# A change to a kernel

A Trainium2 kernel in Tile. Each change is traced through the code before it is run; then its result is given, and at the end why.

## The reference

~~~python
import numpy as np
import jax
import jax.numpy as jnp
def _softmax(x, axis=-1):
    return jax.nn.softmax(x, axis=axis)
def _gelu(x):
    return jax.nn.gelu(x, approximate=True)
def _silu(x):
    return jax.nn.silu(x)
def _sigmoid(x):
    return jax.nn.sigmoid(x)
def _layernorm(x, axis=-1, eps=1e-05):
    m = jnp.mean(x, axis=axis, keepdims=True)
    v = jnp.var(x, axis=axis, keepdims=True)
    return (x - m) / jnp.sqrt(v + eps)
def _scatter_add(tgt, idx, src, axis=0):
    return tgt.at[idx].add(src)
def _segment_sum(src, seg, n):
    return jax.ops.segment_sum(src, seg, n)
kernel_name = 'mk_seq_preln_d1_jaxref_r8_f7b0b5'
def setup_inputs(seed: int=0):
    np.random.seed(seed)
    _w = jnp.asarray
    def _L0_attn_setup():
        import jax, jax.numpy as jnp
        import numpy as np
        import math
        DIM, NHEAD, WINDOW = (128, 16, 128)
        DK = DIM // NHEAD
        key = jax.random.key(seed)
        k1, k2, k3 = jax.random.split(key, 3)
        x = jax.random.normal(k1, (4, 256, DIM), dtype=jnp.float32)
        w_qkv = jax.random.normal(k2, (3 * DIM, DIM), dtype=jnp.float32) * (1.0 / math.sqrt(DIM))
        w_proj = jax.random.normal(k3, (DIM, DIM), dtype=jnp.float32) * (1.0 / math.sqrt(DIM))
        return {'x': x, 'w_qkv': w_qkv, 'w_proj': w_proj}
    _L0_attn_in = _L0_attn_setup()
    def _L0_ffn_setup():
        import jax, jax.numpy as jnp
        import numpy as np
        TOPK = 8
        BN_EPS = 1e-05
        key = jax.random.key(seed)
        ks = jax.random.split(key, 5)
        b, n, d = (2, 128, 128)
        h, nk, kd = (8, 32, 128)
        ne = nk * nk
        scale = 0.02
        return {'inputs': jax.random.normal(ks[0], (b, n, d), jnp.float32), 'gamma': jnp.ones((d,), jnp.float32), 'beta': jnp.zeros((d,), jnp.float32), 'w_q': jax.random.normal(ks[1], (2 * h * kd, d), jnp.float32) * scale, 'keys': jax.random.normal(ks[2], (h, nk, 2, kd), jnp.float32) * scale, 'key_in': jax.random.normal(ks[3], (ne, d), jnp.float32) * scale, 'key_out': jax.random.normal(ks[4], (ne, d), jnp.float32) * scale}
    _L0_ffn_in = _L0_ffn_setup()
    _d = {'L0_attn_x': _L0_attn_in['x'], 'L0_attn_w_qkv': _L0_attn_in['w_qkv'], 'L0_attn_w_proj': _L0_attn_in['w_proj'], 'L0_ffn_gamma': _L0_ffn_in['gamma'], 'L0_ffn_beta': _L0_ffn_in['beta'], 'L0_ffn_w_q': _L0_ffn_in['w_q'], 'L0_ffn_keys': _L0_ffn_in['keys'], 'L0_ffn_key_in': _L0_ffn_in['key_in'], 'L0_ffn_key_out': _L0_ffn_in['key_out']}
    _x0 = _d['L0_attn_x']
    _d['L0_attn_x'] = jax.random.normal(jax.random.fold_in(jax.random.key(seed), 1), (16, 512, 128), dtype=_x0.dtype)
    del _x0
    return _d
def reference(L0_attn_x, L0_attn_w_qkv, L0_attn_w_proj, L0_ffn_gamma, L0_ffn_beta, L0_ffn_w_q, L0_ffn_keys, L0_ffn_key_in, L0_ffn_key_out):
    def _L0_attn_ref(x, w_qkv, w_proj):
        import jax, jax.numpy as jnp
        import numpy as np
        import math
        DIM, NHEAD, WINDOW = (128, 16, 128)
        DK = DIM // NHEAD
        B, T, C = x.shape
        qkv = jnp.einsum('btc,oc->bto', x, w_qkv)
        q, k, v = jnp.split(qkv, 3, axis=-1)
        def heads(t):
            return t.reshape(B, T, NHEAD, DK).transpose(0, 2, 1, 3)
        q, k, v = (heads(q), heads(k), heads(v))
        attn = jnp.einsum('bhqd,bhkd->bhqk', q, k) / math.sqrt(DK)
        idx = jnp.arange(T)
        mask = jnp.abs(idx[None, :] - idx[:, None]) > WINDOW
        attn = jnp.where(mask[None, None], -1000000000.0, attn)
        p = jax.nn.softmax(attn, axis=-1)
        out = jnp.einsum('bhqk,bhkd->bhqd', p, v)
        out = out.transpose(0, 2, 1, 3).reshape(B, T, C)
        return jnp.einsum('btc,oc->bto', out, w_proj)
    def _L0_ffn_ref(inputs, gamma, beta, w_q, keys, key_in, key_out):
        import jax, jax.numpy as jnp
        import numpy as np
        TOPK = 8
        BN_EPS = 1e-05
        b, n, d = inputs.shape
        h, nk, _, kd = keys.shape
        k = TOPK
        x = inputs.reshape(b * n, d)
        mu = jnp.mean(x, axis=0)
        var = jnp.mean(jnp.square(x - mu), axis=0)
        xn = (x - mu) * jax.lax.rsqrt(var + BN_EPS) * gamma + beta
        q = (xn @ w_q.T).reshape(b, n, 2, h, kd).transpose(2, 0, 1, 3, 4)
        sim = jnp.einsum('pbnhd,hkpd->pbnhk', q, keys)
        s, i = jax.lax.top_k(sim, k)
        sx, sy = (s[0], s[1])
        ix, iy = (i[0], i[1])
        all_scores = (sx[..., :, None] + sy[..., None, :]).reshape(b, n, h, k * k)
        all_idx = (ix[..., :, None] * nk + iy[..., None, :]).reshape(b, n, h, k * k)
        scores, pk = jax.lax.top_k(all_scores, k)
        idx = jnp.take_along_axis(all_idx, pk, axis=-1)
        w_down = key_in[idx]
        w_up = key_out[idx]
        o = jnp.einsum('bnd,bnhkd->bnhk', inputs, w_down)
        o = jax.nn.gelu(o, approximate=False) * jax.nn.softmax(scores, axis=-1)
        return jnp.einsum('bnhk,bnhkd->bnd', o, w_up)
    x = L0_attn_x
    x = x + _L0_attn_ref(_layernorm(x, axis=-1), L0_attn_w_qkv, L0_attn_w_proj)
    x = x + _L0_ffn_ref(_layernorm(x, axis=-1), L0_ffn_gamma, L0_ffn_beta, L0_ffn_w_q, L0_ffn_keys, L0_ffn_key_in, L0_ffn_key_out)
    return x
_drawn_inputs = setup_inputs
def setup_inputs(seed=0):
    import zlib
    import numpy as np
    out = dict(_drawn_inputs(seed))
    spreads = {'L0_ffn_gamma': (1.0, 0.6), 'L0_ffn_beta': (0.0, 0.8)}
    factors = {'L0_ffn_w_q': 8.0, 'L0_ffn_keys': 8.0, 'L0_ffn_key_in': 8.0, 'L0_ffn_key_out': 8.0}
    for name, (base, spread) in spreads.items():
        noise = np.random.default_rng([zlib.crc32(name.encode()), seed]).standard_normal(out[name].shape)
        drawn = base * np.exp(spread * noise) if base else spread * noise
        out[name] = jnp.asarray(drawn.astype(out[name].dtype))
    for name, factor in factors.items():
        out[name] = (out[name] * factor).astype(out[name].dtype)
    return out
~~~

## The kernel

This version passes the check below.

~~~python
import math
from contextlib import ExitStack
from itertools import chain
import concourse.bass as bass
import concourse.tile as tile
from concourse import mybir
from concourse._compat import with_exitstack
from concourse.masks import make_identity
F32 = mybir.dt.float32
BF16 = mybir.dt.bfloat16
I32 = mybir.dt.int32
U32 = mybir.dt.uint32
U8 = mybir.dt.uint8
AF = mybir.ActivationFunctionType
ALU = mybir.AluOpType
AX = mybir.AxisListType
PSUM = bass.MemoryType.PSUM
P = 128
EPS = 1e-5
MASKED = 1e9
HIGHEST = 3.4028234663852886e38
LOWEST = -HIGHEST
def bc(ap, axis, n):
    ap = ap.unsqueeze(axis)
    shape = list(ap.shape)
    shape[axis] = n
    return ap.to_broadcast(shape)
def together(*steps):
    steps = list(steps)
    while steps:
        steps = [s for s in steps if next(s, steps) is not steps]
@with_exitstack
def kernel_body(
    ctx: ExitStack,
    tc: tile.TileContext,
    x: bass.AP,
    w_qkv: bass.AP,
    w_proj: bass.AP,
    gamma: bass.AP,
    beta: bass.AP,
    w_q: bass.AP,
    keys: bass.AP,
    key_in: bass.AP,
    key_out: bass.AP,
    out: bass.AP,
):
    nc = tc.nc
    B, T, D = x.shape
    NH = 16
    DK = D // NH
    NQ = T // P
    NG = NH // 4
    H, NK = keys.shape[0], keys.shape[1]
    NE = NK * NK
    NBLK = NE // P
    TOPK = 8
    CH = 4
    NCH = B // CH
    const = ctx.enter_context(tc.tile_pool(name="const", bufs=1))
    keep = ctx.enter_context(tc.tile_pool(name="keep", bufs=1))
    w_qkv_sb = const.tile([P, 3, D], F32, name="w_qkv_sb")
    nc.scalar.dma_start(w_qkv_sb, w_qkv.rearrange("(c o) d -> o c d", o=P))
    w_proj_sb = const.tile([P, D], F32, name="w_proj_sb")
    nc.scalar.dma_start(w_proj_sb, w_proj)
    xs = []
    for b in range(B):
        t = keep.tile([P, NQ, D], F32, name=f"x_{b}")
        nc.sync.dma_start(t, x[b].rearrange("(t p) d -> p t d", p=P))
        xs.append(t)
    ahead = ctx.enter_context(tc.tile_pool(name="ahead", bufs=2))
    gb = const.tile([P, 2], F32, name="gb")
    nc.scalar.dma_start(gb[:, 0:1], gamma.unsqueeze(1))
    nc.scalar.dma_start(gb[:, 1:2], beta.unsqueeze(1))
    NP, NC = P // 2, NE // (P // 2)
    key_out_sb = const.tile([P, NC, D], F32, name="key_out_sb")
    ident = const.tile([P, P], F32, name="ident")
    make_identity(nc, ident)
    ident_bf = const.tile([P, P], BF16, name="ident_bf")
    nc.vector.tensor_copy(ident_bf, ident)
    eps = const.tile([P, 1], F32, name="eps")
    nc.gpsimd.memset(eps, EPS)
    one = const.tile([P, 1], F32, name="one")
    nc.gpsimd.memset(one, 1.0)
    band_f = const.tile([P, 3, P], F32, name="band_f")
    nc.gpsimd.memset(band_f, 0.0)
    for i, sign in ((0, 1), (2, -1)):
        nc.gpsimd.affine_select(
            out=band_f[:, i], in_=band_f[:, i], compare_op=ALU.is_ge, fill=-MASKED,
            base=0, pattern=[[sign, P]], channel_multiplier=-sign,
        )
    band = const.tile([P, 3, P], BF16, name="band")
    nc.vector.tensor_copy(band, band_f)
    def counted(shape, pattern, dtype, name, base=0):
        t_i = const.tile([P] + shape, I32, name=f"{name}_i")
        nc.gpsimd.iota(t_i, pattern=pattern, base=base, channel_multiplier=0)
        if dtype == I32:
            return t_i
        t = const.tile([P] + shape, dtype, name=name)
        nc.vector.tensor_copy(t, t_i)
        return t
    nums_p = counted([NP], [[NC, NP]], F32, "nums_p")
    nums_c = counted([NC], [[1, NC]], F32, "nums_c")
    less_nums = const.tile([P, NP], BF16, name="less_nums")
    nc.vector.tensor_scalar_mul(less_nums, nums_p, -1.0)
    wqT = const.tile([P, D], F32, name="wqT")
    wkT = const.tile([P, D], F32, name="wkT")
    wvT = const.tile([P, D], F32, name="wvT")
    wprojT = const.tile([P, D], F32, name="wprojT")
    key_inT = const.tile([P, NC, NP], F32, name="key_inT")
    wsim = const.tile([P, H * 2 * NK], F32, name="wsim")
    xts = {}
    def load(b):
        xts[b] = ahead.tile([P, T], F32, tag="xt", name=f"xt_{b}")
        nc.sync.dma_start(xts[b], xT[b])
    far = ctx.enter_context(tc.tile_pool(name="far", bufs=1, space=bass.MemoryType.DRAM))
    xT = [far.tile([P, T], F32, name=f"xT_{b}") for b in range(B)]
    bn_st = keep.tile([P, B, 6], F32, name="bn_st")
    out_v = out.rearrange("b (t p) d -> b p t d", p=P)
    with ExitStack() as at:
        ln = at.enter_context(tc.tile_pool(name="ln", bufs=2))
        fix = at.enter_context(tc.tile_pool(name="fix", bufs=1))
        w2 = at.enter_context(tc.tile_pool(name="w2", bufs=2))
        w3 = at.enter_context(tc.tile_pool(name="w3", bufs=3))
        dr = at.enter_context(tc.tile_pool(name="dr", bufs=2, space=bass.MemoryType.DRAM))
        ps_s = at.enter_context(tc.tile_pool(name="ps_s", bufs=3, space=PSUM))
        ps_e = at.enter_context(tc.tile_pool(name="ps_e", bufs=3, space=PSUM))
        ps_o = at.enter_context(tc.tile_pool(name="ps_o", bufs=1, space=PSUM))
        ps_m = at.enter_context(tc.tile_pool(name="ps_m", bufs=1, space=PSUM))
        pw = at.enter_context(tc.tile_pool(name="pw", bufs=2))
        def mm(*args, **kw):
            tc.keep_in_program_order(nc.tensor.matmul(*args, **kw))
        def tr(out, in_, eye):
            tc.keep_in_program_order(nc.tensor.transpose(out, in_, eye))
        wt_ps = ps_e.tile([P, T], F32, tag="e", name="wt_ps")
        for c in range(3):
            tr(wt_ps[:, c * P : (c + 1) * P], w_qkv_sb[:, c], ident)
        tr(wt_ps[:, 3 * P :], w_proj_sb, ident)
        for c, w in enumerate((wqT, wkT, wvT, wprojT)):
            nc.vector.tensor_copy(w, wt_ps[:, c * P : (c + 1) * P])
        def weights_of_experts():
            for v in range(2):
                nc.sync.dma_start(
                    key_out_sb[v * NP : v * NP + NP], key_out.rearrange("(p c) d -> p c d", c=NC)
                )
            loads = [
                (f"key_in_{i}", key_in[4 * P * i : 4 * P * i + 4 * P].rearrange("(c p) d -> p c d", p=P))
                for i in range(2)
            ]
            loads.append(("keys", keys.rearrange("(c a) k p d -> (a k) c (p d)", c=2)))
            loads += [
                (f"w_q_{i}", w_q[4 * P * i : 4 * P * i + 4 * P].rearrange("(c k) d -> k c d", k=P))
                for i in range(4)
            ]
            raw = {}
            def fetch(i):
                if i < len(loads):
                    name, src = loads[i]
                    raw[i] = pw.tile([P, 4, D], F32, tag="raw", name=name)
                    dst = raw[i]
                    if name == "keys":
                        dst = dst.rearrange("q (c p) d -> q c (p d)", p=2)
                    nc.sync.dma_start(dst, src)
            fetch(0)
            fetch(1)
            yield
            yield
            yield
            keysT = fix.tile([P, 2, 2, P], F32, name="keysT")
            for i in range(len(loads)):
                w = raw.pop(i)
                ps = ps_m.tile([P, 4, P], F32, tag="m", name=f"prep_ps_{i}")
                if i < 3:
                    for c in range(4):
                        tr(ps[:, c], w[:, c], ident)
                else:
                    for c in range(4):
                        s, h = divmod(4 * (i - 3) + c, H)
                        mm(
                            ps[:, c, 0:NK], lhsT=w[:, c],
                            rhs=keysT[:, h // 4, s, (h % 4) * NK : (h % 4 + 1) * NK],
                            start=True, stop=True,
                        )
                if i < 2:
                    nc.scalar.copy(
                        key_inT[:, :, NP // 2 * i : NP // 2 * i + NP // 2],
                        ps.rearrange("d k (p c) -> d c (k p)", c=NC),
                    )
                elif i == 2:
                    nc.scalar.copy(keysT.rearrange("p c s k -> p (c s) k"), ps)
                else:
                    s, h = divmod(4 * (i - 3), H)
                    nc.scalar.copy(
                        wsim.rearrange("p (h s k) -> p h s k", s=2, k=NK)[:, h : h + 4, s],
                        ps[:, :, 0:NK],
                    )
                fetch(i + 2)
                yield
                yield
        VW = 32
        vaug = [fix.tile([P, NQ, NH, VW], F32, name=f"vaug_{i}") for i in range(3)]
        NR = 96
        zeros = fix.tile([P, T], BF16, name="zeros")
        nc.gpsimd.memset(zeros, 0.0)
        masked = fix.tile([P, 3 * P], BF16, name="masked")
        NU, NBUF = B * NG, 6
        qst = [fix.tile([P, 4, T], BF16, name=f"qst_{i}") for i in range(NBUF)]
        kst = [fix.tile([P, 4, T], BF16, name=f"kst_{i}") for i in range(NBUF)]
        def clear(i):
            nc.gpsimd.memset(qst[i].bitcast(F32), 0.0)
            nc.gpsimd.memset(kst[i].bitcast(I32), 0x3F803F80)
        clear(0)
        clear(1)
        pieced, attns, norms = {}, {}, {}
        tops, probs, outs = {}, {}, {}
        def ln_stats(bs, name, into):
            n = len(bs) * NQ
            mv = ln.tile([P, CH * NQ, 2], F32, tag=f"mv{name}", name=f"mv{name}_{bs[0]}", bufs=3)
            for i in range(n):
                st = ln.tile([P, 6], F32, tag="st", name=f"st{name}_{bs[0]}_{i}", bufs=4)
                nc.vector.bn_stats(st, xs[bs[i // NQ]][:, i % NQ])
                nc.vector.bn_aggr(mv[:, i], st)
                if i % NQ == NQ - 1:
                    yield
            rstd = ln.tile([P, CH * NQ], F32, tag=f"rs{name}", name=f"rs{name}_{bs[0]}", bufs=3)
            nc.scalar.activation(rstd[:, 0:n], mv[:, 0:n, 1], AF.Sqrt, bias=eps)
            nc.vector.reciprocal(rstd[:, 0:n], rstd[:, 0:n])
            for i, b in enumerate(bs):
                into[b] = mv[:, i * NQ : i * NQ + NQ], rstd[:, i * NQ : i * NQ + NQ]
            yield
        def normalised_T(b, mv, rstd, dst, tag):
            xn = w2.tile([P, NQ, D], F32, tag="xn", name=f"{tag}_{b}")
            for t in range(NQ):
                nc.gpsimd.tensor_scalar(
                    xn[:, t], xs[b][:, t], mv[:, t, 0:1], rstd[:, t : t + 1],
                    ALU.subtract, ALU.mult,
                )
                if t % 2:
                    yield
            ps = ps_m.tile([P, NQ, P], F32, tag="m", name=f"{tag}_ps_{b}")
            for t in range(NQ):
                tr(ps[:, t], xn[:, t], ident)
            nc.scalar.copy(dst, ps.rearrange("p t q -> p (t q)"))
            yield
        def pieces(full, dst, n):
            rest = w2.tile([P, T], F32, tag="rest", name=f"rest_{n}")
            nc.gpsimd.tensor_copy(dst[:, 0], full)
            yield
            nc.gpsimd.tensor_tensor(rest, full, dst[:, 0], ALU.subtract)
            yield
            nc.gpsimd.tensor_copy(dst[:, 1], rest)
            yield
            nc.gpsimd.tensor_tensor(dst[:, 2], rest, dst[:, 1], ALU.subtract)
            yield
        def prepare(b):
            xnT = w2.tile([P, T], F32, tag="xnT", name=f"xnT_{b}")
            yield from normalised_T(b, *norms.pop(b), xnT, "xn")
            for what, w in (("q", wqT), ("k", wkT)):
                ps = ps_m.tile([P, T], F32, tag="m", name=f"{what}_ps_{b}")
                mm(ps, lhsT=w, rhs=xnT, start=True, stop=True)
                full = w2.tile([P, T], F32, tag="full", name=f"{what}f_{b}")
                nc.scalar.mul(full, ps, 1.0 / math.sqrt(DK) if what == "q" else 1.0)
                yield
                pc = w2.tile([P, 3, T], BF16, tag="pc", name=f"{what}p_{b}")
                yield from pieces(full, pc, f"{what}_{b}")
                via = dr.tile([3, P, T], BF16, tag=f"{what}v", name=f"{what}v_{b}")
                nc.sync.dma_start(via.rearrange("s c t -> c s t"), pc)
                pieced[what, b] = via
            va = vaug[b % 3]
            if b < 3:
                nc.gpsimd.memset(va, 0.0)
                nc.gpsimd.memset(va[:, :, :, DK : DK + 1], 1.0)
            v_ps = ps_m.tile([P, NQ, NH, DK], F32, tag="m", name=f"v_ps_{b}")
            for t in range(NQ):
                mm(
                    v_ps[:, t].rearrange("p h k -> p (h k)"),
                    lhsT=xnT[:, t * P : (t + 1) * P], rhs=wvT, start=True, stop=True,
                )
            nc.scalar.copy(va[:, :, :, 0:DK], v_ps)
            yield
        def lay(n):
            b, g = divmod(n, NG)
            if 2 <= n < NBUF:
                clear(n)
            for what, st in (("q", qst[n % NBUF]), ("k", kst[n % NBUF])):
                src = pieced[what, b].rearrange("s (h d) t -> s d h t", d=DK)
                for i in range(3):
                    for j in range(3):
                        r = (3 * i + j) * DK
                        nc.sync.dma_start(
                            st[r : r + DK], src[i if what == "q" else j, :, 4 * g : 4 * g + 4]
                        )
            nc.sync.dma_start(qst[n % NBUF][NR : NR + 3], bc(zeros[0:3], 1, 4))
        def near(t):
            return [u for u in (t - 1, t, t + 1) if 0 <= u < NQ]
        def greatest(n, t):
            q, k = qst[n % NBUF], kst[n % NBUF]
            if t == 0:
                tops[n] = w2.tile([P, NQ, 4], F32, tag="mx", name=f"mx_{n}")
            us = near(t)
            k0, w = us[0] * P, len(us) * P
            from_u = P if t == 0 else 0
            for h in range(4):
                s_ps = ps_s.tile([P, 3, P], F32, tag="s", name=f"s_ps_{n}_{t}_{h}")
                s = s_ps.rearrange("p u k -> p (u k)")[:, 0:w]
                mm(
                    s, lhsT=q[:, h, t * P : (t + 1) * P], rhs=k[:, h, k0 : k0 + w],
                    start=True, stop=True,
                )
                nc.vector.tensor_tensor_reduce(
                    masked[:, 0:w], s, band.rearrange("p u k -> p (u k)")[:, from_u : from_u + w],
                    1.0, LOWEST, ALU.add, ALU.max, tops[n][:, t, h : h + 1],
                )
                yield
        def greatest_pieces(n):
            top = tops.pop(n)
            mp = w2.tile([P, NQ, 3, 4], BF16, tag="mp", name=f"mp_{n}")
            rest = w2.tile([P, NQ, 4], F32, tag="mr", name=f"mr_{n}")
            nc.gpsimd.tensor_scalar_mul(rest, top, -1.0)
            nc.gpsimd.tensor_copy(mp[:, :, 0], rest)
            nc.gpsimd.tensor_tensor(rest, rest, mp[:, :, 0], ALU.subtract)
            nc.gpsimd.tensor_copy(mp[:, :, 1], rest)
            nc.gpsimd.tensor_tensor(mp[:, :, 2], rest, mp[:, :, 1], ALU.subtract)
            tops[n] = mp
        def greatest_rows(n):
            mp = tops.pop(n)
            mT_ps = ps_m.tile([12, NQ, P], BF16, tag="m", name=f"mT_ps_{n}")
            for t in range(NQ):
                tr(mT_ps[:, t], mp[:, t].rearrange("p s h -> p (s h)"), ident_bf)
            mT = w2.tile([12, T], BF16, tag="mT", name=f"mT_{n}")
            nc.scalar.copy(mT, mT_ps.rearrange("r t q -> r (t q)"))
            for i in range(3):
                nc.sync.dma_start(qst[n % NBUF][NR + i : NR + i + 1], mT[4 * i : 4 * i + 4])
        def exponentials(n, u):
            q, k = qst[n % NBUF], kst[n % NBUF]
            ts = near(u)
            q0, w = ts[0] * P, len(ts) * P
            pT = w3.tile([P, 4, 3 * P], F32, tag="pT", name=f"pT_{n}_{u}")
            for h in range(4):
                e_ps = ps_e.tile([P, T], F32, tag="e", name=f"e_ps_{n}_{u}_{h}")
                mm(
                    e_ps[:, 0:w], lhsT=k[:, h, u * P : (u + 1) * P], rhs=q[:, h, q0 : q0 + w],
                    start=True, stop=True,
                )
                nc.scalar.activation(pT[:, h, 0:w], e_ps[:, 0:w], AF.Exp)
                if h % 2:
                    yield
            for t in ts:
                if t != u:
                    side = pT[:, :, (t - ts[0]) * P : (t - ts[0] + 1) * P]
                    sign = 1 if t < u else -1
                    nc.gpsimd.affine_select(
                        out=side, in_=side, compare_op=ALU.is_ge, fill=0.0, base=0,
                        pattern=[[0, 4], [sign, P]], channel_multiplier=-sign,
                    )
            probs[n, u] = pT
        def weigh(n, u):
            b, g = divmod(n, NG)
            ts = near(u)
            q0, w = ts[0] * P, len(ts) * P
            pT = probs.pop((n, u))
            if u == 0:
                outs[n] = ps_o.tile([P, T], F32, tag="o", name=f"o_ps_{n}")
            for j in range(4):
                mm(
                    outs[n][32 * j : 32 * j + 32, q0 : q0 + w], lhsT=vaug[b % 3][:, u, 4 * g + j],
                    rhs=pT[:, j, 0:w], start=u == 0, stop=u == NQ - 1, skip_group_check=True,
                )
            if u == NQ - 1:
                oT = w2.tile([P, T], F32, tag="oT", name=f"oT_{n}")
                nc.scalar.copy(oT, outs[n])
                outs[n] = oT
        def divide(n):
            b, g = divmod(n, NG)
            oT = outs.pop(n)
            if g == 0:
                attns[b] = w2.tile([P, NQ, NH, DK], F32, tag="attn", name=f"attn_{b}")
            t_ps = ps_m.tile([P, NQ, 4, VW], F32, tag="m", name=f"t_ps_{n}")
            for t in range(NQ):
                tr(t_ps[:, t].rearrange("p j k -> p (j k)"), oT[:, t * P : (t + 1) * P], ident)
            rec = w2.tile([P, NQ, 4], F32, tag="rec", name=f"rec_{n}")
            nc.vector.reciprocal(rec, t_ps[:, :, :, DK])
            nc.vector.tensor_tensor(
                attns[b][:, :, 4 * g : 4 * g + 4], t_ps[:, :, :, 0:DK], bc(rec, 3, DK), ALU.mult
            )
        def project(b):
            attn = attns.pop(b)
            a_ps = ps_m.tile([P, NQ, P], F32, tag="m", name=f"a_ps_{b}")
            for t in range(NQ):
                tr(a_ps[:, t], attn[:, t].rearrange("p h k -> p (h k)"), ident)
            aT = w2.tile([P, T], F32, tag="aT", name=f"aT_{b}")
            nc.scalar.copy(aT, a_ps.rearrange("p t q -> p (t q)"))
            yield
            y_ps = ps_m.tile([P, NQ, D], F32, tag="m", name=f"y_ps_{b}")
            for t in range(NQ):
                mm(y_ps[:, t], lhsT=aT[:, t * P : (t + 1) * P], rhs=wprojT, start=True, stop=True)
            nc.vector.tensor_add(xs[b], y_ps, xs[b])
        def second_norm(bs):
            into = {}
            yield from ln_stats(bs, "b", into)
            for b in bs:
                t = w2.tile([P, T], F32, tag="xiT", name=f"xiT_{b}")
                yield from normalised_T(b, *into[b], t, "xi")
                nc.vector.bn_stats(bn_st[:, b], t)
                nc.sync.dma_start(xT[b], t)
        AHEAD, LAID, LATE = 2, 4, 2
        for _ in ln_stats([0], "a", norms):
            pass
        preparing, beside, ending = iter(()), iter(()), iter(())
        for s in range(-2 * NG * NQ, (NU + 1) * NQ):
            n, u = divmod(s, NQ)
            b, g = divmod(n, NG)
            if g == u == 0 and b + 2 < B:
                preparing = prepare(b + 2)
            if g == u == 0 and b == -2:
                beside = chain(ln_stats([1], "a", norms), ln_stats([2, 3], "a", norms))
            if g == 2 and u == 0 and b == 0:
                beside = chain(beside, weights_of_experts())
            if u == 0 and g == 1 and b >= 0 and b % CH == 1 and b // CH + 1 < NCH:
                c = b // CH + 1
                beside = chain(beside, ln_stats(range(c * CH, c * CH + CH), "a", norms))
            if u == 0 and g == 2 and b % CH == 0 and b >= CH:
                beside = chain(beside, second_norm(range(b - CH, b)))
            if u == 0 and g == 1 and b == B - 1:
                beside = chain(beside, second_norm(range(B - CH, B - 1)))
                load(0)
                load(1)
            tops_of = greatest(n + AHEAD, u) if 0 <= n + AHEAD < NU else iter(())
            probs_of = exponentials(n, u) if 0 <= n < NU else iter(())
            next(tops_of, None)
            next(probs_of, None)
            next(tops_of, None)
            if 0 <= s - LATE < NU * NQ:
                weigh(*divmod(s - LATE, NQ))
            together(tops_of, probs_of)
            if u == 0 and 0 <= n + AHEAD - 1 < NU:
                greatest_pieces(n + AHEAD - 1)
            if u == 1 and 0 <= n + AHEAD - 1 < NU:
                greatest_rows(n + AHEAD - 1)
            if u == 2 and 0 <= n - 1 < NU:
                divide(n - 1)
                if n % NG == 0:
                    ending = project(n // NG - 1)
            elif u != 1:
                next(ending, None)
            next(preparing, None)
            if g == NG - 1 and u == NQ - 1:
                for _ in preparing:
                    pass
            next(beside, None)
            if u == NQ - 1 and 0 <= n + LAID < NU:
                lay(n + LAID)
        for _ in ending:
            pass
        for _ in chain(beside, second_norm([B - 1])):
            pass
    bn_mv = const.tile([P, 2], F32, name="bn_mv")
    nc.vector.bn_aggr(bn_mv, bn_st.rearrange("p b s -> p (b s)"))
    bn_a = const.tile([P, 1], F32, name="bn_a")
    nc.scalar.activation(bn_a, bn_mv[:, 1:2], AF.Sqrt, bias=eps)
    nc.vector.reciprocal(bn_a, bn_a)
    nc.vector.tensor_mul(bn_a, bn_a, gb[:, 0:1])
    b2 = ctx.enter_context(tc.tile_pool(name="b2", bufs=2))
    fix = ctx.enter_context(tc.tile_pool(name="fix_cols", bufs=1))
    ps_w = ctx.enter_context(tc.tile_pool(name="ps_w", bufs=2, space=PSUM))
    ps_u = ctx.enter_context(tc.tile_pool(name="ps_u", bufs=1, space=PSUM))
    ps_x = ctx.enter_context(tc.tile_pool(name="ps_x", bufs=3, space=PSUM))
    ps_t = ctx.enter_context(tc.tile_pool(name="ps_t", bufs=1, space=PSUM))
    HK = H * TOPK
    HT, QT = P // 2, P // 4
    NM = QT // 2
    HM = NM // 2
    halves = [slice(v * HT, v * HT + HT) for v in range(2)]
    class InOrder:
        def __init__(self, engine):
            self.engine = engine
        def __getattr__(self, name):
            op = getattr(self.engine, name)
            return lambda *args, **kw: tc.keep_in_program_order(op(*args, **kw))
    pe, dve, act, pool = (InOrder(e) for e in (nc.tensor, nc.vector, nc.scalar, nc.gpsimd))
    cols = []
    for m in range(2):
        col = fix.tile([P, 2, NM, 2, NC], F32, name=f"cols_{m}")
        pool.memset(col, 0.0)
        cols.append(col)
    xbs, downs, gels, gs, ups, outs_T = {}, {}, {}, {}, {}, {}
    sims, tops, cands, idxs, bytes_of, steps_of = {}, {}, {}, {}, {}, {}
    bests, ws, shares, places, shifts, words, nums, turned = {}, {}, {}, {}, {}, {}, {}, {}
    mines, rows, weights = {}, {}, {}
    def scale(b):
        xb = b2.tile([P, T], F32, tag="xb", name=f"xb_{b}")
        dve.tensor_scalar(xb, xts[b], bn_mv[:, 0:1], bn_a, ALU.subtract, ALU.mult)
        act.activation(xb, xb, AF.Identity, bias=gb[:, 1:2])
        xbs[b] = xb
    def down(b, k):
        if k == 0:
            gels[b] = b2.tile([P, NC, NQ, 2, QT], F32, tag="gel", name=f"gel_{b}")
        xt_v = xts[b].rearrange("d (t s v n) -> d v t s n", s=2, v=2, n=QT)
        d_ps = ps_x.tile([P, 2, NQ, 2, QT], F32, tag="x", name=f"dn_ps_{b}_{k}")
        for i in range(2):
            for v in range(2):
                pe.matmul(
                    d_ps[halves[v], i], lhsT=key_inT[:, 2 * k + i], rhs=xt_v[:, v],
                    start=i == 0, stop=i == 1, skip_group_check=True,
                )
        downs[b, k] = d_ps
    def gelu(b, k):
        act.activation(gels[b][:, 2 * k : 2 * k + 2], downs.pop((b, k)), AF.Gelu)
    def score(j):
        b, t = divmod(j, NQ)
        sims[j] = ps_x.tile([P, 2 * H, NK], F32, tag="x", name=f"sim_ps_{j}")
        pe.matmul(
            sims[j].rearrange("p c k -> p (c k)"), lhsT=xbs[b][:, t * P : (t + 1) * P], rhs=wsim,
            start=True, stop=True,
        )
    def take_scores(j):
        sim = b2.tile([P, 2 * H, NK], F32, tag="sim", name=f"sim_{j}")
        act.copy(sim, sims[j])
        sims[j] = sim
    def best_keys(j):
        top = b2.tile([P, H, 2, TOPK], F32, tag="top", name=f"top_{j}")
        tops[j] = top
        for c in range(2 * H):
            dve.max(top[:, c // 2, c % 2], sims[j][:, c])
            if c == 3:
                yield
    def sums_of_keys(j):
        cand = b2.tile([P, H, TOPK, TOPK], F32, tag="cand", name=f"cand_{j}")
        top = tops[j]
        pool.tensor_tensor(cand, bc(top[:, :, 0], 3, TOPK), bc(top[:, :, 1], 2, TOPK), ALU.add)
        cands[j] = cand
    def where_keys(j):
        idx = b2.tile([P, H, 2, TOPK], U32, tag="idx", name=f"idx_{j}")
        sim, top = sims.pop(j), tops.pop(j)
        for c in range(2 * H):
            dve.max_index(idx[:, c // 2, c % 2], top[:, c // 2, c % 2], sim[:, c])
        idxs[j] = idx
    def pack_keys(j):
        packed = b2.tile([P, H, 2, TOPK], U8, tag="packed", name=f"packed_{j}")
        act.copy(packed, idxs.pop(j))
        words_of = packed.rearrange("p h s k -> p (h s k)").bitcast(I32)
        words_of = words_of.rearrange("p (h s u) -> p s h u", h=H, s=2)
        step = b2.tile([P, 2, H], I32, tag="step", name=f"step_{j}")
        pool.tensor_tensor(step, words_of[:, :, :, 1], words_of[:, :, :, 0], ALU.subtract)
        bytes_of[j], steps_of[j] = words_of, step
    def best_sums(j):
        best = b2.tile([P, H, TOPK], F32, tag="best", name=f"best_{j}")
        for h in range(H):
            dve.max(best[:, h], cands[j][:, h].rearrange("p a b -> p (a b)"))
        bests[j] = best
    def less_greatest(j):
        w = b2.tile([P, H, TOPK], F32, tag="w", name=f"w_{j}")
        pool.tensor_tensor(w, bests[j], bc(bests[j][:, :, 0], 2, TOPK), ALU.subtract)
        act.activation(w, w, AF.Exp)
        ws[j] = w
    def where_sums(j):
        place = b2.tile([P, H, TOPK], U32, tag="place", name=f"place_{j}")
        best, cand = bests.pop(j), cands.pop(j)
        for h in range(H):
            dve.max_index(place[:, h], best[:, h], cand[:, h].rearrange("p a b -> p (a b)"))
        place = place.rearrange("p h k -> p (h k)")
        upper = b2.tile([P, 2, HK], U32, tag="upper", name=f"upper_{j}")
        shift = b2.tile([P, 2, HK], U32, tag="shift", name=f"shift_{j}")
        for i, right in enumerate((5, 2)):
            dve.tensor_scalar(
                upper[:, i], place, right, 1, ALU.logical_shift_right, ALU.bitwise_and
            )
        places[j], shifts[j] = upper, shift
        for i, left in enumerate((0, 3)):
            dve.tensor_scalar(
                shift[:, i], place, left, 24, ALU.logical_shift_left, ALU.bitwise_and
            )
    def pick_words(j):
        upper = places.pop(j).bitcast(I32).rearrange("p s (h k) -> p s h k", h=H)
        word = b2.tile([P, 2, H, TOPK], I32, tag="word", name=f"word_{j}")
        pool.tensor_tensor(word, upper, bc(steps_of.pop(j), 3, TOPK), ALU.mult)
        pool.tensor_tensor(word, word, bc(bytes_of.pop(j)[:, :, :, 0], 3, TOPK), ALU.add)
        words[j] = word
    def share_of(j):
        w = ws.pop(j)
        zs = b2.tile([P, H], F32, tag="zs", name=f"zs_{j}")
        dve.tensor_reduce(zs, w, AX.X, ALU.add)
        dve.reciprocal(zs, zs)
        share = b2.tile([P, H, TOPK], F32, tag="share", name=f"share_{j}")
        pool.tensor_tensor(share, w, bc(zs, 2, TOPK), ALU.mult)
        shares[j] = share
    def numbers(j):
        key = words.pop(j).rearrange("p s h k -> p s (h k)").bitcast(U32)
        dve.tensor_tensor(key, key, shifts.pop(j), ALU.logical_shift_right)
        num = b2.tile([P, 3, HK], U32, tag="num", name=f"num_{j}")
        dve.tensor_scalar(num[:, 0], key[:, 0], NK - 1, 5, ALU.bitwise_and, ALU.logical_shift_left)
        dve.tensor_scalar(num[:, 1], key[:, 1], NC, None, ALU.bitwise_and)
        dve.tensor_scalar(num[:, 2], key[:, 1], NC - 1, None, ALU.bitwise_and)
        nums[j] = num
    def turn(j):
        num = b2.tile([P, 3, HK], BF16, tag="num_bf", name=f"num_bf_{j}")
        act.copy(num, nums.pop(j))
        x_ps = ps_t.tile([P, 3, HT], F32, tag="t", name=f"x_ps_{j}")
        share = shares.pop(j).rearrange("p h k -> p (h k)")
        for i, (to, what, eye) in enumerate((
            (2, share, ident), (0, num[:, 0], ident_bf), (0, num[:, 1], ident_bf),
            (1, num[:, 2], ident_bf),
        )):
            for v in range(2):
                pe.matmul(
                    x_ps[halves[v], to], lhsT=what, rhs=eye[:, halves[v]],
                    start=i == 0, stop=i != 1, skip_group_check=True,
                )
        p_bf = b2.tile([P, HT], BF16, tag="p_bf", name=f"p_bf_{j}")
        act.copy(p_bf, x_ps[:, 0])
        wT = b2.tile([P, HT], F32, tag="wT", name=f"wT_{j}")
        act.copy(wT, x_ps[:, 2])
        turned[j] = x_ps, p_bf, wT
    def some(t, m, rows_of=slice(0, P)):
        return t.rearrange("p (v m n) -> p m v n", v=2, m=2)[rows_of, m]
    def ones_of_c(j):
        mine = b2.tile([P, 2, 2, NM, NC], BF16, tag="mine", name=f"mine_{j}")
        dve.tensor_tensor(
            mine.rearrange("p v m n c -> p (v m n) c"), bc(turned[j][0][:, 1], 2, NC),
            bc(nums_c, 1, HT), ALU.is_equal,
        )
        mines[j] = mine
    def weights_at_c(j, m):
        for s in range(2):
            pool.tensor_tensor(
                cols[m][halves[s], :, :, s], mines[j][halves[s], :, m],
                bc(some(turned[j][2], m, halves[s]), 3, NC), ALU.mult,
            )
    def ones_of_p(j, m):
        dve.tensor_tensor(
            rows[j, m][:, 0], bc(some(turned[j][0][:, 0], m)[:, 0], 2, NP), bc(nums_p, 1, NM),
            ALU.is_equal,
        )
    def other_ones_of_p(j, m):
        rows[j, m] = b2.tile([P, 2, NM, NP], F32, tag="row", name=f"row_{j}_{m}")
        for n in range(0, NM, HM):
            off_ps = ps_x.tile([P, HM, NP], F32, tag="x", name=f"off_ps_{j}_{m}_{n}")
            for start, rhs in (
                (True, bc(some(turned[j][1], m)[:, 1, n : n + HM], 2, NP)),
                (False, bc(less_nums, 1, HM)),
            ):
                pe.matmul(off_ps, lhsT=ident_bf, rhs=rhs, start=start, stop=not start)
            off_p = b2.tile([P, HM, NP], BF16, tag="off_p", name=f"off_p_{j}_{m}_{n}")
            act.activation(off_p, off_ps, AF.Square)
            act.activation(rows[j, m][:, 1, n : n + HM], off_p, AF.Relu, bias=one, scale=-1.0)
    def weigh(j, m):
        row, col = rows.pop((j, m)), cols[m]
        w_ps = ps_w.tile([P, NM, 2 * NC], F32, tag="w", name=f"w_ps_{j}_{m}")
        for n in range(NM):
            for v in range(2):
                pe.matmul(
                    w_ps[halves[v], n], lhsT=row[:, v, n],
                    rhs=col[:, v, n].rearrange("p s c -> p (s c)"),
                    start=n == 0, stop=True, skip_group_check=True,
                )
        weights[j, m] = w_ps
    def take_weights(j, m):
        b, t = divmod(j, NQ)
        if t == m == 0:
            gs[b] = b2.tile([P, NC, NQ, 2, QT], F32, tag="g", name=f"g_{b}")
        g = gs[b][:, :, t, :, m * NM : m * NM + NM]
        act.copy(g, weights.pop((j, m)).rearrange("p n (s c) -> p c s n", s=2))
    def weigh_experts(j, m):
        b, t = divmod(j, NQ)
        g = gs[b][:, :, t, :, m * NM : m * NM + NM]
        pool.tensor_tensor(g, g, gels[b][:, :, t, :, m * NM : m * NM + NM], ALU.mult)
    def up(b, cs):
        if 0 in cs:
            ups[b] = ps_u.tile([P, 2, 512], F32, tag="u", name=f"up_ps_{b}")
        for c in cs:
            for v in range(2):
                pe.matmul(
                    ups[b][:, v, 0 : T // 2], lhsT=key_out_sb[halves[v], c],
                    rhs=gs[b][halves[v], c].rearrange("p t s n -> p (t s n)"),
                    start=c == 0, stop=c == NC - 1,
                )
        if NC - 1 in cs:
            oT = b2.tile([P, 2 * NQ, 2, QT], F32, tag="oT", name=f"oT_{b}")
            act.copy(oT, ups.pop(b)[:, :, 0 : T // 2].rearrange("d v (t n) -> d t v n", n=QT))
            outs_T[b] = oT
    def finish(b):
        oT = outs_T.pop(b)
        o_ps = ps_x.tile([P, NQ, D], F32, tag="x", name=f"o_ps_{b}")
        for t in range(NQ):
            pe.transpose(
                o_ps[:, t], oT[:, 2 * t : 2 * t + 2].rearrange("d s v n -> d (s v n)"), ident
            )
        outs_T[b] = o_ps
    def store(b):
        o_sb = b2.tile([P, NQ, D], F32, tag="o_sb", name=f"o_sb_{b}")
        dve.tensor_add(o_sb, outs_T.pop(b), xs[b])
        nc.sync.dma_start(out_v[b], o_sb)
    NB = B * NQ
    scale(0)
    score(0)
    take_scores(0)
    for _ in best_keys(0):
        pass
    sums_of_keys(0)
    for k in range(3):
        down(0, k)
        gelu(0, k)
    def fill(i, place):
        b, t = divmod(i, NQ)
        k = 2 * (t - 1)
        if t % 2:
            if b + 1 == B:
                return
            if place == 0:
                for n in range(3):
                    down(b + 1, k + n)
                gelu(b + 1, k)
                gelu(b + 1, k + 1)
            else:
                down(b + 1, k + 3)
                gelu(b + 1, k + 2)
                gelu(b + 1, k + 3)
        elif t == 0:
            if b > 1:
                up(b - 2, range(8, 14) if place == 0 else range(14, NC))
        elif b > 0:
            up(b - 1, range(6) if place == 0 else range(6, 8))
    for i in range(NB + 1):
        b, t = divmod(i, NQ)
        now, before, behind = i < NB, i > 0, i + 1 < NB
        if now:
            where_keys(i)
            if t == 0 and 0 < b < B - 1:
                load(b + 1)
        if behind:
            score(i + 1)
        if before:
            take_weights(i - 1, 0)
            weigh(i - 1, 1)
        if now:
            pack_keys(i)
        if behind:
            take_scores(i + 1)
        if now:
            best_sums(i)
            less_greatest(i)
        if before:
            weigh_experts(i - 1, 0)
            take_weights(i - 1, 1)
        if i == 0:
            for k in range(3, 8):
                down(0, k)
                gelu(0, k)
        if t == 1 and b > 1:
            finish(b - 2)
        fill(i, 0)
        if now:
            where_sums(i)
            pick_words(i)
            share_of(i)
        if t == 1 and b > 1:
            store(b - 2)
        if before:
            weigh_experts(i - 1, 1)
        if not now:
            break
        tops_of = best_keys(i + 1) if behind else iter(())
        next(tops_of, None)
        numbers(i)
        for _ in tops_of:
            pass
        turn(i)
        other_ones_of_p(i, 0)
        ones_of_c(i)
        if behind:
            sums_of_keys(i + 1)
        weights_at_c(i, 0)
        ones_of_p(i, 0)
        other_ones_of_p(i, 1)
        ones_of_p(i, 1)
        weights_at_c(i, 1)
        fill(i, 1)
        weigh(i, 0)
        if t == 2 and b + 1 < B:
            scale(b + 1)
    up(B - 2, range(14, NC))
    finish(B - 2)
    store(B - 2)
    up(B - 1, range(NC))
    finish(B - 1)
    store(B - 1)
_INS = [
    "L0_attn_x", "L0_attn_w_qkv", "L0_attn_w_proj", "L0_ffn_gamma", "L0_ffn_beta",
    "L0_ffn_w_q", "L0_ffn_keys", "L0_ffn_key_in", "L0_ffn_key_out",
]
_OUTS = [((16, 512, 128), "float32")]
def kernel(**inputs):
    import numpy as _np
    import concourse.bacc as _bacc
    import concourse.tile as _tile
    from concourse import mybir as _mybir
    from concourse.bass_utils import run_bass_kernel_spmd as _run
    nc = _bacc.Bacc("TRN2", target_bir_lowering=False, num_devices=1)
    arrays, args = {}, []
    for name in _INS:
        a = _np.ascontiguousarray(inputs[name])
        arrays[f"in_{name}_dram"] = a
        args.append(
            nc.dram_tensor(
                f"in_{name}_dram", a.shape, _mybir.dt.from_np(a.dtype), kind="ExternalInput"
            ).ap()
        )
    for i, (shape, dtype) in enumerate(_OUTS):
        dt = _mybir.dt.from_np(_np.dtype(dtype))
        args.append(nc.dram_tensor(f"out_{i}_dram", shape, dt, kind="ExternalOutput").ap())
    with _tile.TileContext(nc) as tc:
        kernel_body(tc, *args)
    r = _run(nc, [arrays], core_ids=[0])
    got = tuple(r.results[0][f"out_{i}_dram"] for i in range(len(_OUTS)))
    return got[0]
~~~

## The check

Each version is built for the chip and then run in the instruction-level simulator with its race detector on. The run must end, and the outputs must be finite and agree with the reference within bounds. A version can fail by a data race, a semaphore race, a deadlock, NaN or inf, wrong values, a read of memory that it has not written, or a refusal by the build. The simulator fills memory that was never written with NaN and refuses most reads of bytes that still belong to an earlier tile. Tile gives a tile its slot at its first write; tiles of one tag take their slots in the order in which the code first writes them, while other ready work may be reordered; a deadlock over slots is found when the kernel is built.

## Change 1, to the kernel above

~~~diff
--- before.py
+++ after.py
@@ -459,6 +459,9 @@
     nc.scalar.activation(bn_a, bn_mv[:, 1:2], AF.Sqrt, bias=eps)
     nc.vector.reciprocal(bn_a, bn_a)
     nc.vector.tensor_mul(bn_a, bn_a, gb[:, 0:1])
+    bn_b = const.tile([P, 1], F32, name="bn_b")
+    nc.vector.tensor_mul(bn_b, bn_mv[:, 0:1], bn_a)
+    nc.vector.tensor_sub(bn_b, gb[:, 1:2], bn_b)
     b2 = ctx.enter_context(tc.tile_pool(name="b2", bufs=2))
     fix = ctx.enter_context(tc.tile_pool(name="fix_cols", bufs=1))
     ps_w = ctx.enter_context(tc.tile_pool(name="ps_w", bufs=2, space=PSUM))
@@ -485,11 +488,10 @@
     xbs, downs, gels, gs, ups, outs_T = {}, {}, {}, {}, {}, {}
     sims, tops, cands, idxs, bytes_of, steps_of = {}, {}, {}, {}, {}, {}
     bests, ws, shares, places, shifts, words, nums, turned = {}, {}, {}, {}, {}, {}, {}, {}
-    mines, rows, weights = {}, {}, {}
+    mines, rows, weights, wTs = {}, {}, {}, {}
     def scale(b):
         xb = b2.tile([P, T], F32, tag="xb", name=f"xb_{b}")
-        dve.tensor_scalar(xb, xts[b], bn_mv[:, 0:1], bn_a, ALU.subtract, ALU.mult)
-        act.activation(xb, xb, AF.Identity, bias=gb[:, 1:2])
+        act.activation(xb, xts[b], AF.Identity, bias=bn_b, scale=bn_a)
         xbs[b] = xb
     def down(b, k):
         if k == 0:
@@ -550,8 +552,9 @@
     def less_greatest(j):
         w = b2.tile([P, H, TOPK], F32, tag="w", name=f"w_{j}")
         pool.tensor_tensor(w, bests[j], bc(bests[j][:, :, 0], 2, TOPK), ALU.subtract)
-        act.activation(w, w, AF.Exp)
-        ws[j] = w
+        turned[j] = ps_t.tile([P, 8, HT], F32, tag="t", name=f"x_ps_{j}")
+        ws[j] = turned[j][:, 5].rearrange("p (h k) -> p h k", h=H)
+        act.activation(ws[j], w, AF.Exp)
     def where_sums(j):
         place = b2.tile([P, H, TOPK], U32, tag="place", name=f"place_{j}")
         best, cand = bests.pop(j), cands.pop(j)
@@ -559,7 +562,7 @@
             dve.max_index(place[:, h], best[:, h], cand[:, h].rearrange("p a b -> p (a b)"))
         place = place.rearrange("p h k -> p (h k)")
         upper = b2.tile([P, 2, HK], U32, tag="upper", name=f"upper_{j}")
-        shift = b2.tile([P, 2, HK], U32, tag="shift", name=f"shift_{j}")
+        shift = turned[j][:, 3:5].bitcast(U32)
         for i, right in enumerate((5, 2)):
             dve.tensor_scalar(
                 upper[:, i], place, right, 1, ALU.logical_shift_right, ALU.bitwise_and
@@ -579,13 +582,22 @@
         w = ws.pop(j)
         zs = b2.tile([P, H], F32, tag="zs", name=f"zs_{j}")
         dve.tensor_reduce(zs, w, AX.X, ALU.add)
-        dve.reciprocal(zs, zs)
         share = b2.tile([P, H, TOPK], F32, tag="share", name=f"share_{j}")
-        pool.tensor_tensor(share, w, bc(zs, 2, TOPK), ALU.mult)
+        dve.tensor_tensor(share, w, bc(zs, 2, TOPK), ALU.mult)
         shares[j] = share
+    def turn_shares(j):
+        share = shares.pop(j).rearrange("p h k -> p (h k)")
+        for v in range(2):
+            pe.matmul(
+                turned[j][halves[v], 2], lhsT=share, rhs=ident[:, halves[v]],
+                start=True, stop=True, skip_group_check=True,
+            )
+        wTs[j] = b2.tile([P, HT], F32, tag="wT", name=f"wT_{j}")
+        act.copy(wTs[j], turned[j][:, 2])
     def numbers(j):
-        key = words.pop(j).rearrange("p s h k -> p s (h k)").bitcast(U32)
-        dve.tensor_tensor(key, key, shifts.pop(j), ALU.logical_shift_right)
+        key = shifts.pop(j)
+        word = words.pop(j).rearrange("p s h k -> p s (h k)").bitcast(U32)
+        dve.tensor_tensor(key, word, key, ALU.logical_shift_right)
         num = b2.tile([P, 3, HK], U32, tag="num", name=f"num_{j}")
         dve.tensor_scalar(num[:, 0], key[:, 0], NK - 1, 5, ALU.bitwise_and, ALU.logical_shift_left)
         dve.tensor_scalar(num[:, 1], key[:, 1], NC, None, ALU.bitwise_and)
@@ -594,22 +606,16 @@
     def turn(j):
         num = b2.tile([P, 3, HK], BF16, tag="num_bf", name=f"num_bf_{j}")
         act.copy(num, nums.pop(j))
-        x_ps = ps_t.tile([P, 3, HT], F32, tag="t", name=f"x_ps_{j}")
-        share = shares.pop(j).rearrange("p h k -> p (h k)")
-        for i, (to, what, eye) in enumerate((
-            (2, share, ident), (0, num[:, 0], ident_bf), (0, num[:, 1], ident_bf),
-            (1, num[:, 2], ident_bf),
-        )):
+        x_ps = turned[j]
+        for i, (to, what) in enumerate(((0, num[:, 0]), (0, num[:, 1]), (1, num[:, 2]))):
             for v in range(2):
                 pe.matmul(
-                    x_ps[halves[v], to], lhsT=what, rhs=eye[:, halves[v]],
-                    start=i == 0, stop=i != 1, skip_group_check=True,
+                    x_ps[halves[v], to], lhsT=what, rhs=ident_bf[:, halves[v]],
+                    start=False, stop=i != 0, skip_group_check=True,
                 )
         p_bf = b2.tile([P, HT], BF16, tag="p_bf", name=f"p_bf_{j}")
         act.copy(p_bf, x_ps[:, 0])
-        wT = b2.tile([P, HT], F32, tag="wT", name=f"wT_{j}")
-        act.copy(wT, x_ps[:, 2])
-        turned[j] = x_ps, p_bf, wT
+        turned[j] = x_ps, p_bf, wTs.pop(j)
     def some(t, m, rows_of=slice(0, P)):
         return t.rearrange("p (v m n) -> p m v n", v=2, m=2)[rows_of, m]
     def ones_of_c(j):
@@ -760,6 +766,7 @@
             break
         tops_of = best_keys(i + 1) if behind else iter(())
         next(tops_of, None)
+        turn_shares(i)
         numbers(i)
         for _ in tops_of:
             pass
~~~

### Trace

1. The hunks, in order.
- After `bn_a`: new `bn_b` in `const`, [P, 1] F32, built by `tensor_mul` and `tensor_sub`.
- `wTs` is added; `scale(b)` becomes one ACT instruction reading `xts[b]` with `bias=bn_b, scale=bn_a`.
- `less_greatest`: tag `t` of `ps_t` is now allocated here as [P, 8, HT]; Exp writes row 5 of it.
- `where_sums`: `shift` becomes rows 3:5 of that PSUM tile, seen as U32.
- `share_of`: `dve.reciprocal(zs, zs)` goes, and the product moves from `pool` to `dve`.
- New `turn_shares`: two matmuls into row 2, then a copy to `wTs[j]`.
- `numbers`: the shifted key lands in the PSUM rows 3:5.
- `turn`: three number matmuls with `start=False`; the share matmul and the `wT` copy are gone.
- Main loop: `turn_shares(i)` stands between the first part of `best_keys(i + 1)` and `numbers(i)`.

2. `bn_b`. `tensor_mul(bn_b, bn_mv[:, 0:1], bn_a)` gives mean·a, where `bn_a` already holds gamma/sqrt(var+eps). `tensor_sub(bn_b, gb[:, 1:2], bn_b)` gives beta − mean·a. Both sources are written earlier: `gb` by DMA at the start, `bn_mv` by `bn_aggr`. ACT computes func(scale·in + bias), so `xb` = a·x + beta − mean·a = (x − mean)·a + beta. That is the old value up to rounding. Both pointers are [P, 1] in SBUF, which ACT takes.

3. Does `scale` outlive `xts[b]`? `scale(b + 1)` runs at t == 2 of batch b. `load(b + 1)` is written at t == 0 of batch b and takes the slot of b−1, whose `scale` and `down` come earlier in the code. The read is a tracked tile access, so moving it from DVE to ACT alters only which engine is waited for. Closed.

4. PSUM space. [P, 8, 64] F32 is 8·64·4 = 2048 bytes, exactly one bank. The old [P, 3, 64] was padded to one bank too. Totals: `ps_w` 2 tiles of 16·32·4 = 2048 bytes, 2 banks; `ps_u` 2·512·4 = 4096 bytes, 2 banks; `ps_x` 3; `ps_t` 1. That is 8 of 8, and it fits.

5. Can the earlier first write of tag `t` deadlock with `bufs=1`? For i = 0, Exp(0) takes the free slot. For i = 1, Exp(1) must wait for the last readers of tile 0: `ones_of_c(0)`, `ones_of_p(0, 0)`, `ones_of_p(0, 1)` on DVE and the copy to `p_bf` in `turn(0)` on ACT. All stand in iteration 0, before `less_greatest(1)`. DVE's in-order stream is `ones_of_p(0,1)`, `where_keys(1)`, `best_sums(1)`, and only then `where_sums(1)`, which needs the new tile. None of the readers waits on Exp(1). PE has `weigh(0,0)`, `score(2)` (when present), `weigh(0,1)`; none needs tile 1. A middle trip is alike, and at i = 64 `now` is false so no tile is asked for. No cycle.

6. Operands in `less_greatest` and `where_sums`. The pool subtraction still writes SBUF `w`; only ACT writes row 5, fp32. `ws[j]` is [P, 8, 8]. `shift` is [P, 2, 64] U32, written by DVE `tensor_scalar` with 4-byte elements, legal for PSUM. `place` is U32 in SBUF. The `upper` tile stays in SBUF, which matters as `pick_words` runs on GpSimd and GpSimd cannot access PSUM. Legal.

7. Who else reads the new PSUM views? `share_of` now does it on `dve`: `tensor_reduce(zs, w, ...)` and `tensor_tensor(share, w, bc(zs...))`, one PSUM tensor input each. `numbers` reads `word` from SBUF and `key` from PSUM, again one PSUM input, and writes in place at equal positions. The three `tensor_scalar` calls read PSUM and write the SBUF `num`. `weights_at_c` on pool reads `turned[j][2]`, which is `wTs.pop(j)`, in SBUF. No GpSimd access to PSUM arises.

8. The written-bits. `turn_shares` issues `start=True` for partitions 0–63 and then 64–127, at row 2. By the Trainium skill's PSUM page, this clears the bits of the whole bank on the quadrants written, not the data. So rows 3:5 (`shift`, written in `where_sums(i)`) survive until `numbers(i)`, and row 5 has been consumed by `share` before the matmul. The two halves lie in disjoint quadrants, so neither clears the other's.

9. Then `turn`, all `start=False`. Row 0 takes `num[:, 0]`: bits are clear, so it overwrites and sets them; `num[:, 1]` next adds. Row 1 takes `num[:, 2]`: clear, so overwrite. Row 0 thus holds 32·low bits + the 16 bit, as before. `pe` keeps program order, and `turn_shares(i)` precedes `turn(i)` with no other `start=True` in that bank. The stale bits of tile i−1 are wiped each trip. Closed.

10. Bank collisions: ACT, DVE and PE all touch this bank. These are all accesses to one tile of one tag, and cross-engine pairs on one bank in a tensor get dependencies from the framework. Nothing is left unordered.

11. Names: `turned[j]` is the tile until `turn` rebinds it to the 3-tuple; `where_sums`, `share_of` (through `ws`) and `turn_shares` all run before that. `shifts.pop`, `words.pop`, `shares.pop` and `wTs.pop` each occur once. `wT` with bufs 2 is last read by `weights_at_c(j, 1)`, before `turn_shares(j + 2)`. Fine.

12. The arithmetic in `share_of`. Before: zs = sum of w, `reciprocal`, then w · (1/zs). After: `dve.tensor_reduce(zs, w, AX.X, ALU.add)` and directly `dve.tensor_tensor(share, w, bc(zs, 2, TOPK), ALU.mult)`. Does something else invert `zs`? It is a local of `share_of`, and its only uses are those two lines. Does a later line divide the shares? `turn_shares` multiplies by the identity, the copy is plain, and `weights_at_c` multiplies `mines` by it. `weigh_experts` multiplies by the gelu values, and `up` and `store` only sum. Nothing divides.

13. Size of the error. w holds exp(score − greatest), so its first entry is 1 and zs lies in (1, 8]. The share is w·zs where w/zs is wanted, too large by zs², a factor up to 64. With zs = 2 the weights of that head sum to 4 in place of 1. The expert tables are scaled by 8 (0.16 per entry), so the expert term is a sizeable part of the output next to x, and a scaling by several times is far outside rounding. Every token is hit on every schedule; values stay finite.

14. Weighing. Space, operand legality, written-bits, slot order and the affine rewrite all close. The remaining fault is certain: the softmax denominator is multiplied in, since the reciprocal was dropped while `ALU.mult` stayed. No step before it gives a build or ordering failure, so the run should end and its outputs be finite but wrong. The less certain spot is the PSUM data of rows 3:5 surviving `start=True`, closed by bits-not-data. The forecast is wrong values.

Verdict before the run: it gives wrong values (chance of passing: 3 in 100).

### Result

The version gave wrong values.

~~~text
output 0 (16, 512, 128): relative error 1.437e+00 (under 2e-2 is asked for); farthest at (14, 218, 60): 22.685226440429688 for 1.805264949798584
~~~

## Trying a fix

Steps 12 and 13 found this fault. Output 0's relative error of 1.437e+00 against 2e-2, with 22.685226440429688 for 1.805264949798584 at (14, 218, 60), fits shares multiplied by `zs`. The repair must supply its inverse before the product in `share_of`.

~~~diff
--- before.py
+++ after.py
@@ -583,4 +583,5 @@
         zs = b2.tile([P, H], F32, tag="zs", name=f"zs_{j}")
         dve.tensor_reduce(zs, w, AX.X, ALU.add)
+        dve.reciprocal(zs, zs)
         share = b2.tile([P, H, TOPK], F32, tag="share", name=f"share_{j}")
         dve.tensor_tensor(share, w, bc(zs, 2, TOPK), ALU.mult)
~~~

With `zs` inverted in place, `ALU.mult` again gives w/zs, the softmax share. The product stays on DVE, so no GpSimd instruction touches PSUM. The added instruction works on a small SBUF tile, takes no slot and no bank, and is ordered on one tile. The remaining risk is a second numerical fault hidden by the first, chiefly the PSUM rows 3:5 across `start=True`; steps 8 and 9 speak against it. A pass is likely. Chance of passing: 94 in 100.

The patched version passed the check.

The run confirms that restoring `dve.reciprocal(zs, zs)` cures the wrong values and that no second fault lay behind them within the check's bounds; the patched version was not run on a chip. It gives up only the change's removal of that instruction. The PSUM placement, the product on DVE and the single affine instruction in `scale` all stay, though no run tested any of them alone.

## Why change 1 failed

The deciding rule is that a softmax share is exp(score − greatest) divided by its sum, so where `share_of` forms the share by a product, the factor must be the inverse of the sum; here no later line divides. It comes from the reference's softmax and the code of `share_of`. Before the change, the reciprocal between the reduction and the product supplied that inversion. A chip would compute the same wrong product, since every instruction involved does what it says; this is reasoned, not run on a chip.

The trace in hindsight. The forecast was right. Step 12 decided it, by listing both uses of `zs` and finding nothing downstream that divides; step 13 sized the error. Recounted, the tile is 8·64·4 = 2048 bytes, and the banks are 2 + 2 + 3 + 1 = 8.

The failing run ended with finite values, so in the simulator the doubts about a deadlock on tag `t` and a refused operand are settled. The survival of rows 3:5 across `start=True` is supported by the patched version, which keeps those rows and row 5 and passed. For a chip it rests on the rule that step 8 takes from the PSUM page: bits are cleared and data is not.

To carry over. When a change to a softmax drops or moves the reciprocal of the sum, follow the denominator from its reduction to its last use and check that exactly one inversion or division remains.
